# A change to a kernel

A Trainium2 kernel in raw Bass. Each change is traced through the code before it is run; then its result is given, and at the end why.

## The inputs

From the reference program:

~~~python
kernel_name = 'mk_lm_tower_d1_tok_ids256_r4_cce5fc'
~~~

The reference program's inputs, by name, type and shape:

~~~text
x: int32 [128, 128]
L0_tok_emb_table: float32 [129, 64]
L0_tok_W_in: float32 [64, 64]
L0_tok_b_oah: float32 [64]
L0_attn_w_qkv: float32 [768, 64]
L0_attn_w_out: float32 [64, 256]
L0_attn_b_out: float32 [64]
L0_ffn_gamma: float32 [64]
L0_ffn_beta: float32 [64]
L0_ffn_Wr: float32 [64, 8]
L0_ffn_br: float32 [8]
L0_ffn_W1: float32 [8, 64, 128]
L0_ffn_b1: float32 [8, 128]
L0_ffn_W2: float32 [8, 128, 64]
L0_ffn_b2: float32 [8, 64]
~~~

## The kernel

This version passes the check below. Parts that the changes do not touch are left out, as marked.

~~~python
from contextlib import ExitStack
import concourse.bass as bass
from concourse import mybir
F32 = mybir.dt.float32
F32R = mybir.dt.float32r
BF16 = mybir.dt.bfloat16
I32 = mybir.dt.int32
ALU = mybir.AluOpType
ACT = mybir.ActivationFunctionType
AX = mybir.AxisListType
B, T, C = 128, 128, 64
HEADS, DH = 4, 64
E, H = 8, 128
GB = 4
NG = B // GB
GT = GB * T
VROWS = T + 1
ROW = 3 * C // 2 + C
SCALE = DH ** -0.5
EPS_LN = 1e-5
EPS_NRM = 1e-12
BIG = 3.0e38
def live(unit, count=NG):
    return not isinstance(unit, int) or 0 <= unit < count
def at(k, *steps):
    return isinstance(k, int) and k in steps
def ge(eng, sem, value):
    if not isinstance(value, int) or value > 0:
        eng.wait_ge(sem, value)
def build_program(nc, x, emb_ext, w_in_t, b_oah, w_qkv, w_out_t, b_out, gamma, beta, w_r, b_r,
                  w1, b1_t, w2, b2, out):
    with ExitStack() as ctx:
        def sb(name, shape, dt=F32):
            return ctx.enter_context(nc.sbuf_tensor(name, shape, dt))
        def ps(name):
            return ctx.enter_context(nc.psum_tensor(name, [128, 512], F32))
        def sem(name):
            return ctx.enter_context(nc.semaphore(name))
        def ring(name, shape, dt=F32, n=2):
            return [sb(f"{name}{i}", shape, dt) for i in range(n)]
# ... lines 41 to 44 left out
        minus_half = sb("minus_half", [128, GB])
# ... lines 46 to 51 left out
        emb_f = sb("emb_f", [128, 2, C])
        emb_rest = sb("emb_rest", [128, 2, C])
        emb_tab = sb("emb_tab", [128, 2, ROW])
        emb0 = sb("emb0", [1, C])
        emb0_sq = sb("emb0_sq", [1, C])
# ... lines 57 to 62 left out
        m_hi = sb("m_hi", [128, HEADS * C], F32R)
        m_lo = sb("m_lo", [128, HEADS * C], F32R)
        n_hi = sb("n_hi", [128, HEADS * C], F32R)
        n_lo = sb("n_lo", [128, HEADS * C], F32R)
        w1_f = sb("w1_f", [128, E, H])
        w1_hi = sb("w1_hi", [128, E, H], F32R)
        w1_lo = sb("w1_lo", [128, E, H], F32R)
        b1_sb = sb("b1_sb", [H, E])
        w2_sb = sb("w2_sb", [H, E, C])
        b2_diag = sb("b2_diag", [GB * E, GB * C])
        wr_f = sb("wr_f", [128, E])
        wr_split = sb("wr_split", [128, 2, E], F32R)
        br_bc = sb("br_bc", [128, E])
        gamma2 = sb("gamma2", [128, 1])
        beta2 = sb("beta2", [128, 1])
        descend = sb("descend", [128, GB, E])
# ... lines 79 to 99 left out
        xdiag = ring("xdiag", [128, GB, 2, T])
# ... lines 101 to 115 left out
        top2 = ring("top2", [T, GB])
        eq = ring("eq", [T, GB, E])
        rank = ring("rank", [T, GB, E])
        best = ring("best", [T, GB])
        hot1 = ring("hot1", [T, GB, E])
        hot2 = ring("hot2", [T, GB, E])
        rest = ring("rest", [T, GB, E])
        gap = ring("gap", [T, GB])
        th = ring("th", [T, GB])
        half = sb("half", [T, GB])
        whalf = ring("whalf", [T, GB])
        wfirst = ring("wfirst", [T, GB])
        hdif = ring("hdif", [T, GB, E])
        hmul = ring("hmul", [T, GB, E])
        wfull = ring("wfull", [T, GB, E])
        wT = ring("wT", [GB * E, T])
        hT = ring("hT", [H, E, GT])
        base = ring("base", [T, GB, C])
        prod = ring("prod", [T, E, C])
        moe = ring("moe", [T, GB, C])
        yout = ring("yout", [T, GB, C])
        table = nc.dram_tensor("table", (256, ROW), F32, kind="Internal").ap()
        S = [ps("psS0"), ps("psS1")]
        PT = [ps("psT0"), ps("psT1")]
        O = [ps("psO0"), ps("psO1")]
        M = [ps("psM0"), ps("psM1")]
        s_ld_x, s_ld_emb, s_ld_att, s_ld_ffn = (sem(n) for n in ("ld_x", "ld_emb", "ld_att", "ld_ffn"))
        s_const, s_zero, s_one = sem("const"), sem("zero"), sem("one")
        s_causal = sem("causal_done")
        s_xflt, s_xT, s_keyT, s_len, s_start, s_startf = (sem(n) for n in ("xflt", "xTd", "keyT", "len", "start", "startf"))
        s_emb, s_table, s_e0, s_n0, s_nrm0 = (sem(n) for n in ("emb", "tabled", "e0", "n0", "nrm0d"))
        s_fold, s_split, s_w1 = sem("fold"), sem("split"), sem("w1split")
        s_b2z, s_w_in_zero = sem("b2z"), sem("w_in_zero")
        s_ids = [sem("ids_a"), sem("ids_b")]
        s_rows = [sem("rows_a"), sem("rows_b")]
        (s_rel, pe_n2, s_n2, s_n2g, s_rn, pe_p1, s_p1s, pe_o1, s_cnt, s_rcnt, s_h0, s_h, s_hsum, s_nmean,
         s_xc, s_sq, s_vsum, s_var, s_rstd, s_xn, s_base_h) = (
            sem(f"a_{n}") for n in ("rel", "pe_n2", "n2", "n2g", "rn", "pe_p1", "p1s", "pe_o1", "cnt", "rcnt", "h0",
                                    "h", "hsum", "nmean", "xc", "sq", "vsum", "var", "rstd", "xn", "base_h"))
        (pe_d, s_xdiag, s_xhi, s_xs, pe_z, s_z, pe_u01, pe_u23, s_u01, s_u23) = (
            sem(f"a_{n}") for n in ("pe_d", "xdiag", "xhi", "xs", "pe_z", "z", "pe_u01", "pe_u23", "u01", "u23"))
        (pe_dots, s_nmax, s_exp, pe_t, s_pt, pe_v, s_rden, s_on, s_attn, s_h1) = (
# ... lines 158 to 172 left out
        LOOP_A = (4, 30)
        LOOP_B = (4, 32)
        HALVES = (0, 64)
        FFN_LOADED = 16 * (11 + GB)
        L, Y, Dp, Lg, Wb = S, O, M[1], M[0], PT[0]
        def steps(step, first, end):
            for k in range(first, end):
                step(k, k % 2)
        def looped(eng, step, loop):
            with eng.Fori(loop[0] // 2, loop[1] // 2) as i:
                step(2 * i, 0)
                step(2 * i + 1, 1)
        def sweeps(eng, attention_step, expert_step, handover):
            steps(attention_step, 0, LOOP_A[0])
            looped(eng, attention_step, LOOP_A)
            steps(attention_step, LOOP_A[1], NG + 3)
            handover()
            steps(expert_step, 2, LOOP_B[0])
            looped(eng, expert_step, LOOP_B)
            steps(expert_step, LOOP_B[1], NG + 3)
        @block.sync
        def _(sp):
            sp.dma_start(x_int[:], x).then_inc(s_ld_x, 16)
            sp.dma_start(emb_f[:], emb_ext.rearrange("(c p) n -> p c n", p=128)).then_inc(s_ld_emb, 16)
            sp.dma_start(emb0[:], emb_ext[T:T + 1, :]).then_inc(s_ld_emb, 16)
            for d in range(2):
                sp.dma_start(qkv[:, :, d, :], w_qkv.rearrange("(c e) d -> e c d", e=DH)).then_inc(s_ld_att, 16)
            sp.dma_start(wo[:], w_out_t.rearrange("(h e) o -> e h o", e=DH)).then_inc(s_ld_att, 16)
            sp.wait_ge(s_w_in_zero, 1)
            for d in range(2):
                sp.dma_start(w_in_diag[d * C:d * C + C, d], w_in_t).then_inc(s_ld_att, 16)
            sp.dma_start(b_oah_bc[:], b_oah.partition_broadcast(128)).then_inc(s_ld_att, 16)
            sp.dma_start(b_out_bc[:], b_out.partition_broadcast(128)).then_inc(s_ld_att, 16)
            sp.wait_ge(s_emb, 1)
            sp.dma_start(table.rearrange("(c p) n -> p c n", p=128), emb_tab[:]).then_inc(s_table, 16)
            sp.wait_ge(s_table, 16)
            sp.wait_ge(s_start, 1)
            def step(k, par):
                ge(sp, s_rel, k - 1)
                sp.dma_start(ids[par][:], ids_flat[bass.ds(k * GT, GT)].partition_broadcast(128)) \
                  .then_inc(s_ids[par], 16)
                ge(sp, pe_p1, k - 1)
                for b in range(GB):
                    first = sp.value_load(start_i[0:1, bass.ds(k * GB + b, 1)], min_val=0, max_val=T)
                    sp.dma_start(pe_rows[par][:, b, :], table[bass.ds(first, T), :]).then_inc(s_rows[par], 16)
            steps(step, 0, 2)
            looped(sp, step, (2, NG))
            def store(k, par):
                ge(sp, b_final, k + 1)
                sp.dma_start(out[bass.ds(k * GB, GB)].rearrange("b t c -> t b c"), yout[par][:]) \
                  .then_inc(s_store[par], 16)
            steps(store, 0, 2)
            looped(sp, store, (2, NG))
            for par in range(2):
                sp.wait_ge(s_store[par], 16 * NG // 2)
        @block.gpsimd
        def _(pool):
            pool.memset(ident[:], 0.0).then_inc(s_zero, 1)
            pool.memset(causal[:], 1.0).then_inc(s_one, 1)
            pool.wait_ge(s_zero, 1)
            pool.affine_select(out=ident[:], in_=ident[:], compare_op=ALU.not_equal, fill=1.0, base=0,
                               pattern=[[-1, 128]], channel_multiplier=1).then_inc(s_const, 1)
            pool.wait_ge(s_one, 1)
            pool.affine_select(out=causal[:], in_=causal[:], compare_op=ALU.is_ge, fill=0.0, base=0,
                               pattern=[[-1, T]], channel_multiplier=1).then_inc(s_causal, 1)
            pool.memset(b2_diag[:], 0.0).then_inc(s_b2z, 1)
            pool.dma_start(w1_f[0:C], w1.rearrange("e d h -> d e h")).then_inc(s_ld_ffn, 16)
            pool.dma_start(w1_f[C:128], w1.rearrange("e d h -> d e h")).then_inc(s_ld_ffn, 16)
            pool.dma_start(b1_sb[:], b1_t).then_inc(s_ld_ffn, 16)
            pool.dma_start(w2_sb[:], w2.rearrange("e h c -> h e c")).then_inc(s_ld_ffn, 16)
            pool.dma_start(br_bc[:], b_r.partition_broadcast(128)).then_inc(s_ld_ffn, 16)
            for d in range(2):
                pool.dma_start(wr_f[d * C:d * C + C], w_r).then_inc(s_ld_ffn, 16)
                pool.dma_start(gamma2[d * C:d * C + C], gamma.unsqueeze(1)).then_inc(s_ld_ffn, 16)
                pool.dma_start(beta2[d * C:d * C + C], beta.unsqueeze(1)).then_inc(s_ld_ffn, 16)
            pool.wait_ge(s_b2z, 1)
            for b in range(GB):
                pool.dma_start(b2_diag[b * E:b * E + E, b * C:b * C + C], b2).then_inc(s_ld_ffn, 16)
            pool.wait_ge(s_split, 1)
            pool.wait_ge(s_ld_att, 112)
            def add_pair(m_attn, col, par):
                ge(pool, s_on, 2 * m_attn + 2)
                ge(pool, s_attn, m_attn - 1)
                pool.tensor_tensor(heads2[par][:], onorm[par][:, :, 0:2, :], onorm[par][:, :, 2:4, :], ALU.add) \
                    .then_inc(s_heads2, 1)
                pool.wait_ge(s_heads2, m_attn + 1)
                ge(pool, s_h1, m_attn - 1)
                pool.tensor_tensor(attn[par][:], heads2[par][:, :, 0, :], heads2[par][:, :, 1, :], ALU.add) \
                    .then_inc(s_attn, 1)
                pool.wait_ge(s_attn, m_attn + 1)
                dst = resid[:, bass.ds(col, 2), :]
                pool.tensor_tensor(dst, dst, attn[par][:], ALU.add).then_inc(s_h1, 1)
            def mask_columns(k, par):
                ge(pool, pe_n2, k - 1)
                pool.tensor_copy(maskg[par][:], maskT[:, bass.ds(k * GB, GB)]).then_inc(s_maskg, 1)
            pool.wait_ge(s_keyT, 1)
            mask_columns(0, 0)
            def squares(k, par):
                if at(k, 0):
                    pool.wait_ge(s_xn, NG)
                pool.wait_ge(b_nmean, k + 1)
                ge(pool, b_xn, k - 1)
                pool.tensor_tensor(xc[par][:], resid[:, bass.ds(k * GB, GB), :],
                                   nmean[par][:].unsqueeze(2).broadcast_to([T, GB, C]), ALU.add).then_inc(b_xc, 1)
                ge(pool, b_vsum, k - 1)
                pool.wait_ge(b_xc, k + 1)
                pool.tensor_tensor(sq[par][:], xc[par][:], xc[par][:], ALU.mult).then_inc(b_sq, 1)
            def inverse_deviation(k, par):
                pool.wait_ge(b_var, k + 1)
                pool.tensor_tensor(rstd[par][:], var[par][:], minus_half[:], ALU.pow).then_inc(b_rstd, 1)
            def step(k, par):
                a = k - 2
                if live(k):
                    ge(pool, s_p1s, k - 1)
                    pool.wait_ge(s_n2g, k + 1)
                    pool.tensor_tensor(rn[par][:], n2g[par][:], minus_half[:, 0:GB // 2], ALU.pow).then_inc(s_rn, 1)
                if live(k + 1):
                    mask_columns(k + 1, 1 - par)
                if live(a - 1):
                    ge(pool, s_base_h, a)
                    add_pair(2 * (a - 1), (a - 1) * GB, 0)
                if live(k):
                    pool.wait_ge(s_h0, k + 1)
                    ge(pool, s_hsum, k - 1)
                    ge(pool, s_base_h, k - 1)
                    pool.tensor_tensor(hcur[par][:], h0[par][:], b_oah_bc[:].unsqueeze(1).broadcast_to([T, GB, C]),
                                       ALU.add).then_inc(s_h, 1)
                    pool.wait_ge(s_h, k + 1)
                    pool.tensor_tensor(resid[:, bass.ds(k * GB, GB), :], hcur[par][:],
                                       b_out_bc[:].unsqueeze(1).broadcast_to([T, GB, C]), ALU.add).then_inc(s_base_h, 1)
                    pool.wait_ge(s_nmean, k + 1)
                    ge(pool, s_xn, k - 1)
                    pool.tensor_tensor(xc[par][:], hcur[par][:], nmean[par][:].unsqueeze(2).broadcast_to([T, GB, C]),
                                       ALU.add).then_inc(s_xc, 1)
                    ge(pool, s_vsum, k - 1)
                    pool.wait_ge(s_xc, k + 1)
                    pool.tensor_tensor(sq[par][:], xc[par][:], xc[par][:], ALU.mult).then_inc(s_sq, 1)
                if live(k):
                    pool.wait_ge(s_var, k + 1)
                    pool.tensor_tensor(rstd[par][:], var[par][:], minus_half[:], ALU.pow).then_inc(s_rstd, 1)
                if at(k, NG, NG + 1):
                    squares(k - NG, par)
                    inverse_deviation(k - NG, par)
                if live(a - 1):
                    add_pair(2 * (a - 1) + 1, (a - 1) * GB + 2, 1)
            def expert_step(k, par):
# ... lines 319 to 321 left out
                if live(k - 2):
                    g = k - 2
                    pool.wait_ge(b_th, g + 1)
                    pool.tensor_tensor(whalf[par][:], th[par][:], half[:], ALU.mult).then_inc(b_whalf, 1)
                    pool.wait_ge(b_whalf, g + 1)
                    ge(pool, b_hmul, g - 1)
                    pool.tensor_tensor(wfirst[par][:], whalf[par][:], half[:], ALU.add).then_inc(b_wfirst, 1)
                    pool.wait_ge(b_hot2, g + 1)
                    pool.tensor_tensor(hdif[par][:], hot1[par][:], hot2[par][:], ALU.subtract).then_inc(b_hdif, 1)
                    pool.wait_ge(b_hdif, g + 1)
                    pool.wait_ge(b_wfirst, g + 1)
                    pool.tensor_tensor(hmul[par][:], hdif[par][:],
                                       wfirst[par][:].unsqueeze(2).broadcast_to([T, GB, E]), ALU.mult).then_inc(b_hmul, 1)
                    ge(pool, b_prod, 4 * (g - 1))
                    ge(pool, bpe_wT, g - 1)
                    pool.wait_ge(b_hmul, g + 1)
                    pool.tensor_tensor(wfull[par][:], hmul[par][:], hot2[par][:], ALU.add).then_inc(b_w, 1)
                if live(k):
                    inverse_deviation(k, par)
                if live(k - 3):
# ... lines 342 to 344 left out
                    ge(pool, s_store[opp], 8 * (g - opp))
                    pool.tensor_tensor(yout[opp][:], moe[opp][:], base[opp][:], ALU.add).then_inc(b_final, 1)
            def handover():
                pass
            sweeps(pool, step, expert_step, handover)
        @block.tensor
        def _(pe):
            pe.wait_ge(s_const, 1)
            pe.wait_ge(s_xflt, 1)
            pe.transpose(M[0][:, 0:B], x_flt[:], ident[:]).then_inc(s_xT, 1)
            pe.wait_ge(s_keyT, 2)
            pe.matmul(M[1][0:1, 0:B], ones_col[:], maskT[:], start=True, stop=True).then_inc(s_len, 1)
            pe.wait_ge(s_startf, 1)
            pe.wait_ge(s_e0, 1)
            starts = start_f[:].rearrange("o (m d) -> o d m", d=2)
            for d in range(2):
                last = pe.matmul(O[0][d * C:d * C + C, 0:B // 2], emb0_sq[:], starts[:, d], start=True, stop=True)
            last.then_inc(s_n0, 1)
            pe.wait_ge(s_ld_att, 112)
            for h in range(HEADS):
                pe.matmul(S[0][:, h * C:h * C + C], qkv[:, h, :, :], qkv[:, HEADS + h, 0, :], start=True, stop=True)
            for h in range(HEADS):
                last = pe.matmul(S[1][:, h * C:h * C + C], qkv[:, 2 * HEADS + h, :, :], wo[:, h, :],
                                 start=True, stop=True)
            last.then_inc(s_fold, 1)
            pe.wait_ge(s_split, 1)
            pe.wait_ge(s_nrm0, 1)
            pe.wait_ge(s_keyT, 3)
            pe.wait_ge(s_ld_ffn, FFN_LOADED)
            pe.wait_ge(s_w1, 2)
            def dots(s, b, par, a):
                q = b % 2
                if b == 0:
                    ge(pe, s_z, a + 1)
                ge(pe, s_exp, s - 1)
                for p in range(2):
                    last = pe.matmul(S[q][:, 2 * p * T:2 * p * T + 2 * T], z[p][par][:, b * T:b * T + T],
                                     xdiag[par][:, b, :, :], start=True, stop=True)
                last.then_inc(pe_dots, 1)
            def turn(s, q):
                ge(pe, s_exp, s + 1)
                ge(pe, s_pt, s - 1)
                for h in range(HEADS):
                    last = pe.transpose(PT[q][:, h * T:h * T + T], prob[q][:, h, :], ident[:])
                last.then_inc(pe_t, 1)
# ... lines 390 to 401 left out
            def turn_x(g, r):
                if at(g, 0):
                    pe.wait_ge(s_u01, NG)
                pe.wait_ge(b_xn, g + 1)
                ge(pe, b_xT, g)
                for i in range(GB):
                    last = pe.transpose(Dp[:, i * T:i * T + T], xn[r][:, i, :, :], ident[:])
                last.then_inc(bpe_d, 1)
            def logits(g, r):
                if at(g, 0):
                    pe.wait_ge(s_u23, NG)
                pe.wait_ge(b_xs, g + 1)
                ge(pe, b_lg, g)
                for i in range(GB):
                    last = pe.matmul(Lg[:, i * 2 * E:(i + 1) * 2 * E], xs2[r][:, i * T:i * T + T], wr_split[:],
                                     start=True, stop=True)
                last.then_inc(bpe_lg, 1)
            def step(k, par):
                a, opp = k - 2, 1 - par
                if live(a):
                    dots(4 * a, 0, par, a)
# ... lines 423 to 461 left out
                        last = pe.matmul(M[0][:, m * 2 * C:(m + 1) * 2 * C], p1s[par][:, m * T:m * T + T], w_in_diag[:],
                                         start=True, stop=True)
                    last.then_inc(pe_o1, 1)
                if live(a - 1):
                    weigh(4 * a - 1, 3, opp, a - 1)
                if live(a):
                    dots(4 * a + 2, 2, par, a)
                    turn(4 * a + 1, 1)
                if live(k - 1):
                    pe.wait_ge(s_xs, k)
                    pe.wait_ge(s_xdiag, k)
                    ge(pe, s_h0, k + 1 if live(k) else 0)
                    for p in range(2):
                        bank = M[1 - p]
                        pe.matmul(bank[:], m_hi[:, p * 2 * C:(p + 1) * 2 * C], xs[opp][:], start=True, stop=False)
                        last = pe.matmul(bank[:], m_lo[:, p * 2 * C:(p + 1) * 2 * C], xs[opp][:], start=False, stop=True)
                    last.then_inc(pe_z, 1)
                if live(a):
                    weigh(4 * a, 0, par, a)
# ... lines 481 to 497 left out
            def expert_step(k, par):
                opp = 1 - par
                for b in range(GB):
                    for e in (2 * b, 2 * b + 1):
                        if live(k - 2):
# ... lines 503 to 506 left out
                            pe.matmul(L[e % 2][:], w1_hi[:, e, :], xs2[par][:], start=True, stop=False)
                            pe.matmul(L[e % 2][:], w1_lo[:, e, :], xs2[par][:], start=False, stop=True).then_inc(bpe_l1, 1)
                    if b == 1 and live(k - 1):
                        turn_x(k - 1, opp)
# ... lines 511 to 527 left out
                    if b == 3 and live(k - 2):
                        pe.wait_ge(b_wT, k - 1)
                        pe.matmul(Wb[:, 0:GB * C], wT[par][:], b2_diag[:], start=True, stop=True).then_inc(bpe_yb, 1)
            def handover():
                pe.wait_ge(s_exp, B)
                pe.wait_ge(s_pt, B)
                pe.wait_ge(s_on, B)
            sweeps(pe, step, expert_step, handover)
        @block.scalar
        def _(act):
            def exps(s, q):
                ge(act, s_nmax, s + 1)
                ge(act, pe_t, s - 1)
                for h in range(HEADS):
                    last = act.activation(prob[q][:, h, :], S[q][:, h * T:h * T + T], ACT.Exp, bias=nmax[q][:, h:h + 1])
                last.then_inc(s_exp, 1)
            def take_turned(s, q):
                ge(act, pe_t, s + 1)
                ge(act, pe_v, s - 1)
                act.copy(probT[q][:], PT[q][:].rearrange("p (h i) -> p h i", h=HEADS)).then_inc(s_pt, 1)
            act.wait_ge(s_split, 1)
            act.wait_ge(s_ld_ffn, FFN_LOADED)
            def scale_x(g, r):
                act.wait_ge(bpe_d, g + 1)
                ge(act, b_xs, g - 1)
                act.activation(xT[r][:], Dp[:], ACT.Identity, scale=gamma2[:], bias=beta2[:]).then_inc(b_xT, 1)
            def step(k, par):
                a, opp = k - 2, 1 - par
                if live(a):
                    exps(4 * a, 0)
                if live(a - 1):
                    take_turned(4 * a - 1, 1)
                if live(k - 1):
                    act.wait_ge(pe_d, k)
                    ge(act, pe_dots, 4 * (k - 2))
                    ge(act, s_xs, k - 2)
                    src = M[1][:].rearrange("p (b t) -> p b t", b=GB)
                    act.copy(xdiag[opp][0:C, :, 0, :], src[0:C])
                    act.copy(xdiag[opp][C:128, :, 1, :], src[C:128]).then_inc(s_xdiag, 1)
                if at(k, NG + 1):
                    scale_x(0, opp)
                if live(a):
                    exps(4 * a + 1, 1)
                if live(a):
                    take_turned(4 * a, 0)
                if live(a):
                    exps(4 * a + 2, 0)
                if live(k - 1):
                    act.wait_ge(pe_z, k)
                    ge(act, pe_dots, 4 * (k - 2))
                    act.copy(z[0][opp][:], M[1][:])
                    act.copy(z[1][opp][:], M[0][:]).then_inc(s_z, 1)
                if live(a):
                    take_turned(4 * a + 1, 1)
                if live(a):
                    exps(4 * a + 3, 1)
                if live(k - 1):
                    act.wait_ge(pe_u01, k)
                    ge(act, pe_v, 4 * (k - 2))
                    act.copy(u[opp][:, 0:2, :, 0:C], M[1][:].rearrange("p (b h c) -> p b h c", b=2, h=HEADS)) \
                       .then_inc(s_u01, 1)
                    act.wait_ge(pe_u23, k)
                    act.copy(u[opp][:, 2:4, :, 0:C], M[0][:].rearrange("p (b h c) -> p b h c", b=2, h=HEADS)) \
                       .then_inc(s_u23, 1)
                if live(a):
                    take_turned(4 * a + 2, 0)
            def expert_step(k, par):
                opp = 1 - par
                for e in range(E):
                    if live(k - 2):
                        g, n = k - 2, 8 * (k - 2) + e
                        act.wait_ge(bpe_l1, n + 1)
                        if e % 2 == 0:
                            ge(act, bpe_y, 4 * (g - 1))
                        act.activation(hT[par][:, e, :], L[e % 2][:], ACT.Gelu, bias=b1_sb[:, e:e + 1]).then_inc(b_gelu, 1)
                    if e == 2 and live(k - 1):
                        scale_x(k - 1, opp)
# ... lines 605 to 613 left out
            def handover():
                pass
            sweeps(act, step, expert_step, handover)
        @block.vector
        def _(dve):
            dve.memset(ones_col[:], 1.0)
            dve.memset(ones_bf[:], 1.0)
            dve.memset(minus_half[:], -0.5)
            dve.memset(w_in_diag[:], 0.0).then_inc(s_w_in_zero, 1)
            dve.memset(half[:], 0.5)
            dve.memset(emb_tab[:], 0.0)
            for r in range(2):
                dve.memset(xdiag[r][:], 0.0)
                dve.memset(u[r][:, :, :, C:C + 1], 1.0)
            for w in (m_lo, n_lo):
                dve.memset(w[C:128].bitcast(F32), 0.0)
            dve.memset(w1_lo[C:128].bitcast(F32), 0.0)
            dve.memset(wr_split[C:128, 1].bitcast(F32), 0.0)
            for e in range(E):
                dve.memset(descend[:, :, e:e + 1], float(E - e))
            dve.wait_ge(s_ld_x, 16)
            dve.tensor_copy(x_flt[:], x_int[:]).then_inc(s_xflt, 1)
            dve.wait_ge(s_xT, 1)
            dve.tensor_scalar(maskT[:], M[0][:, 0:B], 0.0, None, ALU.not_equal).then_inc(s_keyT, 1)
            dve.tensor_scalar(key[:], M[0][:, 0:B], 0.0, -0.5, ALU.is_equal, ALU.mult).then_inc(s_keyT, 1)
            dve.wait_ge(s_keyT, 2)
            dve.tensor_tensor(key[:], key[:], M[0][:, 0:B], ALU.add).then_inc(s_keyT, 1)
            dve.wait_ge(s_len, 1)
            dve.tensor_scalar(start_f[:], M[1][0:1, 0:B], -1.0, float(T), ALU.mult, ALU.add).then_inc(s_startf, 1)
            dve.wait_ge(s_startf, 1)
            dve.tensor_copy(start_i[:], start_f[:]).then_inc(s_start, 1)
            chain = s_emb_chain = sem("emb_chain")
            dve.wait_ge(s_ld_emb, 32)
            dve.tensor_tensor(emb0_sq[:], emb0[:], emb0[:], ALU.mult).then_inc(s_e0, 1)
            parts = emb_tab[:].bitcast(BF16)
            dve.tensor_copy(parts[:, :, 0:C], emb_f[:]).then_inc(chain, 1)
            dve.tensor_tensor(emb_tab[:, :, 3 * C // 2:ROW], emb_f[:], emb_f[:], ALU.mult)
            dve.wait_ge(chain, 1)
            dve.tensor_tensor(emb_rest[:], emb_f[:], parts[:, :, 0:C], ALU.subtract).then_inc(chain, 1)
            dve.wait_ge(chain, 2)
            dve.tensor_copy(parts[:, :, C:2 * C], emb_rest[:]).then_inc(chain, 1)
            dve.wait_ge(chain, 3)
            dve.tensor_tensor(emb_rest[:], emb_rest[:], parts[:, :, C:2 * C], ALU.subtract).then_inc(chain, 1)
            dve.wait_ge(chain, 4)
            dve.tensor_copy(parts[:, :, 2 * C:3 * C], emb_rest[:]).then_inc(s_emb, 1)
            dve.wait_ge(s_n0, 1)
            dve.tensor_copy(nrm0[:], O[0][:, 0:B // 2]).then_inc(s_nrm0, 1)
            dve.wait_ge(s_fold, 1)
            dve.tensor_scalar(m_hi[:], S[0][:, 0:HEADS * C], SCALE, None, ALU.mult)
            dve.tensor_copy(n_hi[:], S[1][:, 0:HEADS * C]).then_inc(chain, 1)
            dve.wait_ge(chain, 5)
            dve.scalar_tensor_tensor(m_lo[0:C], S[0][0:C, 0:HEADS * C], SCALE, m_hi[0:C].bitcast(F32), ALU.mult, ALU.subtract)
            dve.tensor_tensor(n_lo[0:C], S[1][0:C, 0:HEADS * C], n_hi[0:C].bitcast(F32), ALU.subtract).then_inc(s_split, 1)
            def relation(k, par):
                dve.wait_ge(s_ids[par], 8 * (k - par) + 16)
                ge(dve, pe_o1, k - 1)
                for b in range(GB):
                    last = dve.scalar_tensor_tensor(rel[par][:, b, :], ids[par][:, b * T:b * T + T],
                                                    key[:, bass.ds(k * GB + b, 1)], causal[:], ALU.is_equal, ALU.mult)
                last.then_inc(s_rel, 1)
            def maxima(s, q):
                ge(dve, pe_dots, s + 1)
                ge(dve, s_exp, s - 1)
                dve.tensor_reduce(nmax[q][:], S[q][:].rearrange("p (h j) -> p h j", h=HEADS), AX.X, ALU.max,
                                  negate=True).then_inc(s_nmax, 1)
            def sums(s, b):
                q = b % 2
                ge(dve, pe_v, s + 1)
                ge(dve, s_on, s - 1)
                src = O[q][:, 0:HEADS * (C + 1)].rearrange("p (h c) -> p h c", h=HEADS)
                dve.reciprocal(rden[q][:], src[:, :, C]).then_inc(s_rden, 1)
            def divide(s, b, freed):
                q, m, half = b % 2, b // 2, b % 2
                src = O[q][:, 0:HEADS * (C + 1)].rearrange("p (h c) -> p h c", h=HEADS)
                if half == 0:
                    ge(dve, s_heads2, freed)
                ge(dve, s_rden, s + 1)
                dve.tensor_tensor(onorm[m][:, half], src[:, :, 0:C], rden[q][:].unsqueeze(2).broadcast_to([T, HEADS, C]),
                                  ALU.mult).then_inc(s_on, 1)
            def bcast(t, n):
                return t[:].unsqueeze(2).broadcast_to([T, GB, n])
            def route_logits(g, r):
                dve.wait_ge(bpe_lg, g + 1)
                ge(dve, b_lg, g)
                parts = Lg[:, 0:2 * GB * E].rearrange("p (b w e) -> p b w e", b=GB, w=2)
                dve.tensor_tensor(lg_part[:], parts[:, :, 1, :], br_bc[:].unsqueeze(1).broadcast_to([T, GB, E]), ALU.add) \
                   .then_inc(b_lg_part, 1)
            def route_logits_sum(g, r):
                ge(dve, b_rest, g - 1)
                dve.wait_ge(b_lg_part, g + 1)
                parts = Lg[:, 0:2 * GB * E].rearrange("p (b w e) -> p b w e", b=GB, w=2)
                dve.tensor_tensor(lg[r][:], lg_part[:], parts[:, :, 0, :], ALU.add).then_inc(b_lg, 1)
            def route_top(g, r):
                ge(dve, b_gap, g - 1)
                dve.wait_ge(b_lg, g + 1)
                dve.tensor_reduce(top[r][:], lg[r][:], AX.X, ALU.max).then_inc(b_top, 1)
            def route_equal(g, r):
                ge(dve, b_rank2, g - 1)
                dve.wait_ge(b_top, g + 1)
                dve.tensor_tensor(eq[r][:], lg[r][:], bcast(top[r], E), ALU.is_equal).then_inc(b_eq, 1)
            def route_rank(g, r):
                ge(dve, b_hot2, g - 1)
                dve.wait_ge(b_eq, g + 1)
                dve.tensor_tensor(rank[r][:], eq[r][:], descend[:], ALU.mult).then_inc(b_rank, 1)
            def route_best(g, r):
                dve.wait_ge(b_rank, g + 1)
                dve.tensor_reduce(best[r][:], rank[r][:], AX.X, ALU.max).then_inc(b_best, 1)
            def route_hot(g, r):
                ge(dve, b_hdif, g - 1)
                dve.wait_ge(b_best, g + 1)
                dve.tensor_tensor(hot1[r][:], rank[r][:], bcast(best[r], E), ALU.is_equal).then_inc(b_hot1, 1)
            def route_rest(g, r):
                ge(dve, b_eq2, g - 1)
                dve.wait_ge(b_hot1, g + 1)
                dve.scalar_tensor_tensor(rest[r][:], hot1[r][:], -BIG, lg[r][:], ALU.mult, ALU.add).then_inc(b_rest, 1)
            def route_top2(g, r):
                dve.wait_ge(b_rest, g + 1)
                dve.tensor_reduce(top2[r][:], rest[r][:], AX.X, ALU.max).then_inc(b_top2, 1)
            def route_equal2(g, r):
                dve.wait_ge(b_top2, g + 1)
                dve.tensor_tensor(eq[r][:], rest[r][:], bcast(top2[r], E), ALU.is_equal).then_inc(b_eq2, 1)
                ge(dve, b_th, g - 1)
                dve.tensor_tensor(gap[r][:], top[r][:], top2[r][:], ALU.subtract).then_inc(b_gap, 1)
            def route_rank2(g, r):
                dve.wait_ge(b_eq2, g + 1)
                dve.tensor_tensor(rank[r][:], eq[r][:], descend[:], ALU.mult).then_inc(b_rank2, 1)
            def route_best2(g, r):
                dve.wait_ge(b_rank2, g + 1)
                dve.tensor_reduce(best[r][:], rank[r][:], AX.X, ALU.max).then_inc(b_best2, 1)
            def route_hot2(g, r):
                ge(dve, b_w, g - 1)
                dve.wait_ge(b_best2, g + 1)
                dve.tensor_tensor(hot2[r][:], rank[r][:], bcast(best[r], E), ALU.is_equal).then_inc(b_hot2, 1)
            def mix(g, b, r):
                s, q = 4 * g + b, b % 2
                dve.wait_ge(bpe_y, s + 1)
                dve.wait_ge(b_w, g + 1)
                ge(dve, b_moe, s - 1)
                dve.tensor_tensor(prod[q][:], Y[q][:].rearrange("p (e c) -> p e c", e=E),
                                  wfull[r][:, b, :].unsqueeze(2).broadcast_to([T, E, C]), ALU.mult).then_inc(b_prod, 1)
            def mix_sum(g, b, r):
                s, q = 4 * g + b, b % 2
                if b == 0:
                    ge(dve, b_final, g - 1)
                dve.wait_ge(b_prod, s + 1)
                dve.tensor_reduce(moe[r][:, b, :], prod[q][:].rearrange("p e c -> p c e"), AX.X, ALU.add) \
                   .then_inc(b_moe, 1)
            def ln_sum(k, par):
                if at(k, 0):
                    dve.wait_ge(s_rstd, NG)
                    dve.wait_ge(pe_d, NG)
                dve.wait_ge(s_h1, 2 * (k + 1) if isinstance(k, int) else 2 * k + 2)
                ge(dve, b_nmean, k - 1)
                dve.tensor_reduce(hsum[par][:], resid[:, bass.ds(k * GB, GB), :], AX.X, ALU.add).then_inc(b_hsum, 1)
            def ln_mean(k, par):
                ge(dve, b_xc, k - 1)
                dve.wait_ge(b_hsum, k + 1)
                dve.tensor_scalar(nmean[par][:], hsum[par][:], -1.0 / C, None, ALU.mult).then_inc(b_nmean, 1)
            def ln_square_sum(k, par):
                dve.wait_ge(b_sq, k + 1)
                ge(dve, b_var, k - 1)
                dve.tensor_reduce(vsum[par][:], sq[par][:], AX.X, ALU.add).then_inc(b_vsum, 1)
            def ln_variance(k, par):
                ge(dve, b_rstd, k - 1)
                dve.wait_ge(b_vsum, k + 1)
                dve.tensor_scalar(var[par][:], vsum[par][:], (1.0 + EPS_LN) / C, EPS_LN ** 2, ALU.mult, ALU.add) \
                   .then_inc(b_var, 1)
            def ln_normalise(k, par):
                dve.wait_ge(b_rstd, k + 1)
                ge(dve, bpe_d, k - 1)
                dve.tensor_tensor(xn[par][:], xc[par][:].unsqueeze(2).broadcast_to([T, GB, 2, C]),
                                  rstd[par][:].unsqueeze(2).unsqueeze(3).broadcast_to([T, GB, 2, C]),
                                  ALU.mult).then_inc(b_xn, 1)
            def x_high(g, r):
                dve.wait_ge(b_xT, g + 1)
                ge(dve, bpe_l1, 8 * (g - 1))
                dve.tensor_copy(xs2[r][:], xT[r][:]).then_inc(b_xhi, 1)
            def x_low(g, r):
                dve.wait_ge(b_xhi, g + 1)
                dve.tensor_tensor(xs2[r][C:128], xT[r][C:128], xs2[r][C:128].bitcast(F32), ALU.subtract).then_inc(b_xs, 1)
            dve.wait_ge(s_causal, 1)
            dve.wait_ge(s_keyT, 3)
            relation(0, 0)
            dve.wait_ge(s_ld_ffn, FFN_LOADED)
            dve.tensor_copy(wr_split[:, 0], wr_f[:])
            dve.tensor_copy(w1_hi[:], w1_f[:]).then_inc(s_w1, 1)
            dve.wait_ge(s_w1, 1)
            dve.tensor_tensor(wr_split[0:C, 1], wr_f[0:C], wr_split[0:C, 0].bitcast(F32), ALU.subtract)
            dve.tensor_tensor(w1_lo[0:C], w1_f[0:C], w1_hi[0:C].bitcast(F32), ALU.subtract).then_inc(s_w1, 1)
            def step(k, par):
                a, opp = k - 2, 1 - par
                if live(a):
                    maxima(4 * a, 0)
                if live(k):
                    dve.wait_ge(pe_n2, k + 1)
                    dve.tensor_tensor(n2[par][:], M[1][:, 0:GB // 2], nrm0[:, bass.ds(k * (GB // 2), GB // 2)], ALU.add) \
                       .then_inc(s_n2, 1)
                if live(a - 1):
                    sums(4 * a - 3, 1)
                if live(k):
                    ge(dve, s_rn, k - 1)
                    dve.wait_ge(s_n2, k + 1)
                    dve.tensor_scalar(n2g[par][:], n2[par][:], EPS_NRM ** 2, None, ALU.max).then_inc(s_n2g, 1)
                if live(a - 1):
                    divide(4 * a - 3, 1, 0)
# ... lines 819 to 821 left out
                if live(k):
# ... lines 823 to 825 left out
                    dve.tensor_tensor(p1s[par][:].rearrange("p (m t) -> p m t", m=GB // 2),
                                      M[0][:, 0:GB // 2 * T].rearrange("p (m t) -> p m t", m=GB // 2),
                                      rn[par][:].unsqueeze(2).broadcast_to([128, GB // 2, T]), ALU.mult).then_inc(s_p1s, 1)
                if live(a):
                    maxima(4 * a + 1, 1)
                if live(k - 1):
                    dve.wait_ge(s_xdiag, k)
                    ge(dve, pe_u23, k - 2)
                    xs_v = xs[opp][:].rearrange("p (b t) -> p b t", b=GB)
                    dve.tensor_copy(xs_v[C:128], xdiag[opp][C:128, :, 1, :]).then_inc(s_xhi, 1)
                    dve.tensor_copy(xs_v[0:C], xdiag[opp][0:C, :, 0, :])
                    dve.wait_ge(s_xhi, k)
                    dve.tensor_tensor(xs_v[C:128], xdiag[opp][C:128, :, 1, :], xs_v[C:128].bitcast(F32),
                                      ALU.subtract).then_inc(s_xs, 1)
                if at(k, NG + 1):
                    x_high(0, opp)
                    x_low(0, opp)
                if live(k):
                    dve.wait_ge(pe_o1, k + 1)
                    ge(dve, s_rcnt, k - 1)
                    dve.tensor_scalar(cnt[par][:], M[0][:, GB * C:GB * C + GB], 1.0, None, ALU.max).then_inc(s_cnt, 1)
                if live(a - 1):
                    sums(4 * a - 1, 3)
                if live(k):
# ... lines 850 to 854 left out
                    dve.tensor_tensor(h0[par][:], M[0][:, 0:GB * C].rearrange("p (b c) -> p b c", b=GB),
                                      rcnt[par][:].unsqueeze(2).broadcast_to([T, GB, C]), ALU.mult).then_inc(s_h0, 1)
                if live(a - 1):
                    divide(4 * a - 1, 3, 0)
                if live(a):
                    maxima(4 * a + 2, 0)
                if live(k):
                    dve.wait_ge(s_h, k + 1)
                    ge(dve, s_nmean, k - 1)
                    dve.tensor_reduce(hsum[par][:], hcur[par][:], AX.X, ALU.add).then_inc(s_hsum, 1)
                if live(k):
                    ge(dve, s_xc, k - 1)
                    dve.wait_ge(s_hsum, k + 1)
                    dve.tensor_scalar(nmean[par][:], hsum[par][:], -1.0 / C, None, ALU.mult).then_inc(s_nmean, 1)
                if at(k, NG, NG + 1):
                    ln_sum(k - NG, par)
# ... lines 871 to 879 left out
                    route_logits_sum(0, opp)
                if at(k, NG, NG + 1):
                    ln_square_sum(k - NG, par)
                    ln_variance(k - NG, par)
                if at(k, NG + 1):
                    for stage in (route_top, route_equal, route_rank, route_best, route_hot):
                        stage(0, opp)
                if at(k, NG, NG + 1):
                    ln_normalise(k - NG, par)
                if live(k):
                    dve.wait_ge(s_sq, k + 1)
                    ge(dve, s_var, k - 1)
                    dve.tensor_reduce(vsum[par][:], sq[par][:], AX.X, ALU.add).then_inc(s_vsum, 1)
                    ge(dve, s_rstd, k - 1)
                    dve.wait_ge(s_vsum, k + 1)
                    dve.tensor_scalar(var[par][:], vsum[par][:], 1.0 / C, EPS_LN, ALU.mult, ALU.add).then_inc(s_var, 1)
                if live(k + 1):
                    relation(k + 1, opp)
                if live(k):
                    ge(dve, pe_d, k - 1)
                    dve.wait_ge(s_rstd, k + 1)
                    dve.tensor_tensor(xn[par][:], xc[par][:].unsqueeze(2).broadcast_to([T, GB, 2, C]),
                                      rstd[par][:].unsqueeze(2).unsqueeze(3).broadcast_to([T, GB, 2, C]),
                                      ALU.mult).then_inc(s_xn, 1)
            def expert_step(k, par):
                opp = 1 - par
# ... lines 906 to 966 left out
            def handover():
                pass
            sweeps(dve, step, expert_step, handover)
def kernel(x, L0_tok_emb_table, L0_tok_W_in, L0_tok_b_oah, L0_attn_w_qkv, L0_attn_w_out, L0_attn_b_out,
# ... lines 971 to 984 left out
    args = [nc.dram_tensor(name, a.shape, mybir.dt.from_np(a.dtype), kind="ExternalInput").ap()
            for name, a in arrays.items()]
    out = nc.dram_tensor("out", (B, T, C), F32, kind="ExternalOutput").ap()
# ... lines 988 to 991 left out
~~~

## The check

Each version is built for the chip and then run in the instruction-level simulator with its race detector on. The run must end, and the outputs must be finite and agree with the reference within bounds. A version can fail by a data race, a semaphore race, a deadlock, NaN or inf, wrong values, a read of memory that it has not written, or a refusal by the build. The simulator fills memory that was never written with NaN and refuses most reads of bytes that still belong to an earlier tile.

## Change 1, to the kernel above

~~~diff
--- before.py
+++ after.py
@@ -122,6 +122,7 @@
         rest = ring("rest", [T, GB, E])
         gap = ring("gap", [T, GB])
         th = ring("th", [T, GB])
+        warm = sb("warm", [128, 1])
         half = sb("half", [T, GB])
         whalf = ring("whalf", [T, GB])
         wfirst = ring("wfirst", [T, GB])
@@ -145,6 +146,7 @@
         s_xflt, s_xT, s_keyT, s_len, s_start, s_startf = (sem(n) for n in ("xflt", "xTd", "keyT", "len", "start", "startf"))
         s_emb, s_table, s_e0, s_n0, s_nrm0 = (sem(n) for n in ("emb", "tabled", "e0", "n0", "nrm0d"))
         s_fold, s_split, s_w1 = sem("fold"), sem("split"), sem("w1split")
+        s_fixed, s_emb_chain, s_split_hi = sem("fixed"), sem("emb_chain"), sem("split_hi")
         s_b2z, s_w_in_zero = sem("b2z"), sem("w_in_zero")
         s_ids = [sem("ids_a"), sem("ids_b")]
         s_rows = [sem("rows_a"), sem("rows_b")]
@@ -236,19 +238,17 @@
             pool.affine_select(out=causal[:], in_=causal[:], compare_op=ALU.is_ge, fill=0.0, base=0,
                                pattern=[[-1, T]], channel_multiplier=1).then_inc(s_causal, 1)
             pool.memset(b2_diag[:], 0.0).then_inc(s_b2z, 1)
-            pool.dma_start(w1_f[0:C], w1.rearrange("e d h -> d e h")).then_inc(s_ld_ffn, 16)
-            pool.dma_start(w1_f[C:128], w1.rearrange("e d h -> d e h")).then_inc(s_ld_ffn, 16)
-            pool.dma_start(b1_sb[:], b1_t).then_inc(s_ld_ffn, 16)
-            pool.dma_start(w2_sb[:], w2.rearrange("e h c -> h e c")).then_inc(s_ld_ffn, 16)
-            pool.dma_start(br_bc[:], b_r.partition_broadcast(128)).then_inc(s_ld_ffn, 16)
-            for d in range(2):
-                pool.dma_start(wr_f[d * C:d * C + C], w_r).then_inc(s_ld_ffn, 16)
-                pool.dma_start(gamma2[d * C:d * C + C], gamma.unsqueeze(1)).then_inc(s_ld_ffn, 16)
-                pool.dma_start(beta2[d * C:d * C + C], beta.unsqueeze(1)).then_inc(s_ld_ffn, 16)
-            pool.wait_ge(s_b2z, 1)
-            for b in range(GB):
-                pool.dma_start(b2_diag[b * E:b * E + E, b * C:b * C + C], b2).then_inc(s_ld_ffn, 16)
-            pool.wait_ge(s_split, 1)
+            for r in range(2):
+                pool.memset(xdiag[r][:], 0.0)
+                pool.memset(u[r][:, :, :, C:C + 1], 1.0)
+            for w in (m_lo, n_lo):
+                pool.memset(w[:].bitcast(F32), 0.0)
+            pool.memset(w1_lo[:].bitcast(F32), 0.0)
+            pool.memset(wr_split[:].bitcast(F32), 0.0)
+            for e in range(E):
+                last = pool.memset(descend[:, :, e:e + 1], float(E - e))
+            last.then_inc(s_fixed, 1)
+            pool.wait_ge(s_w_in_zero, 1)
             pool.wait_ge(s_ld_att, 112)
             def add_pair(m_attn, col, par):
                 ge(pool, s_on, 2 * m_attn + 2)
@@ -352,7 +352,7 @@
             pe.wait_ge(s_const, 1)
             pe.wait_ge(s_xflt, 1)
             pe.transpose(M[0][:, 0:B], x_flt[:], ident[:]).then_inc(s_xT, 1)
-            pe.wait_ge(s_keyT, 2)
+            pe.wait_ge(s_keyT, 1)
             pe.matmul(M[1][0:1, 0:B], ones_col[:], maskT[:], start=True, stop=True).then_inc(s_len, 1)
             pe.wait_ge(s_startf, 1)
             pe.wait_ge(s_e0, 1)
@@ -367,11 +367,9 @@
                 last = pe.matmul(S[1][:, h * C:h * C + C], qkv[:, 2 * HEADS + h, :, :], wo[:, h, :],
                                  start=True, stop=True)
             last.then_inc(s_fold, 1)
-            pe.wait_ge(s_split, 1)
             pe.wait_ge(s_nrm0, 1)
+            pe.wait_ge(s_fixed, 1)
             pe.wait_ge(s_keyT, 3)
-            pe.wait_ge(s_ld_ffn, FFN_LOADED)
-            pe.wait_ge(s_w1, 2)
             def dots(s, b, par, a):
                 q = b % 2
                 if b == 0:
@@ -410,6 +408,8 @@
             def logits(g, r):
                 if at(g, 0):
                     pe.wait_ge(s_u23, NG)
+                    pe.wait_ge(s_ld_ffn, FFN_LOADED)
+                    pe.wait_ge(s_w1, 2)
                 pe.wait_ge(b_xs, g + 1)
                 ge(pe, b_lg, g)
                 for i in range(GB):
@@ -468,6 +468,8 @@
                     dots(4 * a + 2, 2, par, a)
                     turn(4 * a + 1, 1)
                 if live(k - 1):
+                    if at(k, 1):
+                        pe.wait_ge(s_split, 1)
                     pe.wait_ge(s_xs, k)
                     pe.wait_ge(s_xdiag, k)
                     ge(pe, s_h0, k + 1 if live(k) else 0)
@@ -535,6 +537,22 @@
             sweeps(pe, step, expert_step, handover)
         @block.scalar
         def _(act):
+            act.wait_ge(s_w_in_zero, 1)
+            act.activation(warm[:], minus_half[:, 0:1], ACT.Exp)
+            act.wait_ge(s_table, 16)
+            act.dma_start(w1_f[0:C], w1.rearrange("e d h -> d e h")).then_inc(s_ld_ffn, 16)
+            act.dma_start(w1_f[C:128], w1.rearrange("e d h -> d e h")).then_inc(s_ld_ffn, 16)
+            act.dma_start(b1_sb[:], b1_t).then_inc(s_ld_ffn, 16)
+            act.dma_start(w2_sb[:], w2.rearrange("e h c -> h e c")).then_inc(s_ld_ffn, 16)
+            act.dma_start(br_bc[:], b_r.partition_broadcast(128)).then_inc(s_ld_ffn, 16)
+            for d in range(2):
+                act.dma_start(wr_f[d * C:d * C + C], w_r).then_inc(s_ld_ffn, 16)
+                act.dma_start(gamma2[d * C:d * C + C], gamma.unsqueeze(1)).then_inc(s_ld_ffn, 16)
+                act.dma_start(beta2[d * C:d * C + C], beta.unsqueeze(1)).then_inc(s_ld_ffn, 16)
+            act.wait_ge(s_b2z, 1)
+            for b in range(GB):
+                act.dma_start(b2_diag[b * E:b * E + E, b * C:b * C + C], b2).then_inc(s_ld_ffn, 16)
+            act.wait_ge(s_fixed, 1)
             def exps(s, q):
                 ge(act, s_nmax, s + 1)
                 ge(act, pe_t, s - 1)
@@ -545,9 +563,9 @@
                 ge(act, pe_t, s + 1)
                 ge(act, pe_v, s - 1)
                 act.copy(probT[q][:], PT[q][:].rearrange("p (h i) -> p h i", h=HEADS)).then_inc(s_pt, 1)
-            act.wait_ge(s_split, 1)
-            act.wait_ge(s_ld_ffn, FFN_LOADED)
             def scale_x(g, r):
+                if at(g, 0):
+                    act.wait_ge(s_ld_ffn, FFN_LOADED)
                 act.wait_ge(bpe_d, g + 1)
                 ge(act, b_xs, g - 1)
                 act.activation(xT[r][:], Dp[:], ACT.Identity, scale=gamma2[:], bias=beta2[:]).then_inc(b_xT, 1)
@@ -621,49 +639,32 @@
             dve.memset(minus_half[:], -0.5)
             dve.memset(w_in_diag[:], 0.0).then_inc(s_w_in_zero, 1)
             dve.memset(half[:], 0.5)
-            dve.memset(emb_tab[:], 0.0)
-            for r in range(2):
-                dve.memset(xdiag[r][:], 0.0)
-                dve.memset(u[r][:, :, :, C:C + 1], 1.0)
-            for w in (m_lo, n_lo):
-                dve.memset(w[C:128].bitcast(F32), 0.0)
-            dve.memset(w1_lo[C:128].bitcast(F32), 0.0)
-            dve.memset(wr_split[C:128, 1].bitcast(F32), 0.0)
-            for e in range(E):
-                dve.memset(descend[:, :, e:e + 1], float(E - e))
             dve.wait_ge(s_ld_x, 16)
             dve.tensor_copy(x_flt[:], x_int[:]).then_inc(s_xflt, 1)
+            dve.wait_ge(s_ld_emb, 32)
+            parts = emb_tab[:].bitcast(BF16)
+            dve.tensor_copy(parts[:, :, 0:C], emb_f[:]).then_inc(s_emb_chain, 1)
+            dve.tensor_tensor(emb_tab[:, :, 3 * C // 2:ROW], emb_f[:], emb_f[:], ALU.mult)
+            dve.wait_ge(s_emb_chain, 1)
+            dve.tensor_tensor(emb_rest[:], emb_f[:], parts[:, :, 0:C], ALU.subtract).then_inc(s_emb_chain, 1)
+            dve.tensor_tensor(emb0_sq[:], emb0[:], emb0[:], ALU.mult).then_inc(s_e0, 1)
+            dve.wait_ge(s_emb_chain, 2)
+            dve.tensor_copy(parts[:, :, C:2 * C], emb_rest[:]).then_inc(s_emb_chain, 1)
             dve.wait_ge(s_xT, 1)
             dve.tensor_scalar(maskT[:], M[0][:, 0:B], 0.0, None, ALU.not_equal).then_inc(s_keyT, 1)
+            dve.wait_ge(s_emb_chain, 3)
+            dve.tensor_tensor(emb_rest[:], emb_rest[:], parts[:, :, C:2 * C], ALU.subtract).then_inc(s_emb_chain, 1)
             dve.tensor_scalar(key[:], M[0][:, 0:B], 0.0, -0.5, ALU.is_equal, ALU.mult).then_inc(s_keyT, 1)
+            dve.wait_ge(s_emb_chain, 4)
+            dve.tensor_copy(parts[:, :, 2 * C:3 * C], emb_rest[:]).then_inc(s_emb, 1)
+            dve.wait_ge(s_len, 1)
+            dve.tensor_scalar(start_f[:], M[1][0:1, 0:B], -1.0, float(T), ALU.mult, ALU.add).then_inc(s_startf, 1)
             dve.wait_ge(s_keyT, 2)
             dve.tensor_tensor(key[:], key[:], M[0][:, 0:B], ALU.add).then_inc(s_keyT, 1)
-            dve.wait_ge(s_len, 1)
-            dve.tensor_scalar(start_f[:], M[1][0:1, 0:B], -1.0, float(T), ALU.mult, ALU.add).then_inc(s_startf, 1)
             dve.wait_ge(s_startf, 1)
             dve.tensor_copy(start_i[:], start_f[:]).then_inc(s_start, 1)
-            chain = s_emb_chain = sem("emb_chain")
-            dve.wait_ge(s_ld_emb, 32)
-            dve.tensor_tensor(emb0_sq[:], emb0[:], emb0[:], ALU.mult).then_inc(s_e0, 1)
-            parts = emb_tab[:].bitcast(BF16)
-            dve.tensor_copy(parts[:, :, 0:C], emb_f[:]).then_inc(chain, 1)
-            dve.tensor_tensor(emb_tab[:, :, 3 * C // 2:ROW], emb_f[:], emb_f[:], ALU.mult)
-            dve.wait_ge(chain, 1)
-            dve.tensor_tensor(emb_rest[:], emb_f[:], parts[:, :, 0:C], ALU.subtract).then_inc(chain, 1)
-            dve.wait_ge(chain, 2)
-            dve.tensor_copy(parts[:, :, C:2 * C], emb_rest[:]).then_inc(chain, 1)
-            dve.wait_ge(chain, 3)
-            dve.tensor_tensor(emb_rest[:], emb_rest[:], parts[:, :, C:2 * C], ALU.subtract).then_inc(chain, 1)
-            dve.wait_ge(chain, 4)
-            dve.tensor_copy(parts[:, :, 2 * C:3 * C], emb_rest[:]).then_inc(s_emb, 1)
             dve.wait_ge(s_n0, 1)
             dve.tensor_copy(nrm0[:], O[0][:, 0:B // 2]).then_inc(s_nrm0, 1)
-            dve.wait_ge(s_fold, 1)
-            dve.tensor_scalar(m_hi[:], S[0][:, 0:HEADS * C], SCALE, None, ALU.mult)
-            dve.tensor_copy(n_hi[:], S[1][:, 0:HEADS * C]).then_inc(chain, 1)
-            dve.wait_ge(chain, 5)
-            dve.scalar_tensor_tensor(m_lo[0:C], S[0][0:C, 0:HEADS * C], SCALE, m_hi[0:C].bitcast(F32), ALU.mult, ALU.subtract)
-            dve.tensor_tensor(n_lo[0:C], S[1][0:C, 0:HEADS * C], n_hi[0:C].bitcast(F32), ALU.subtract).then_inc(s_split, 1)
             def relation(k, par):
                 dve.wait_ge(s_ids[par], 8 * (k - par) + 16)
                 ge(dve, pe_o1, k - 1)
@@ -794,12 +795,20 @@
             dve.wait_ge(s_causal, 1)
             dve.wait_ge(s_keyT, 3)
             relation(0, 0)
-            dve.wait_ge(s_ld_ffn, FFN_LOADED)
-            dve.tensor_copy(wr_split[:, 0], wr_f[:])
-            dve.tensor_copy(w1_hi[:], w1_f[:]).then_inc(s_w1, 1)
-            dve.wait_ge(s_w1, 1)
-            dve.tensor_tensor(wr_split[0:C, 1], wr_f[0:C], wr_split[0:C, 0].bitcast(F32), ALU.subtract)
-            dve.tensor_tensor(w1_lo[0:C], w1_f[0:C], w1_hi[0:C].bitcast(F32), ALU.subtract).then_inc(s_w1, 1)
+            dve.wait_ge(s_fixed, 1)
+            dve.wait_ge(s_fold, 1)
+            dve.tensor_scalar(m_hi[:], S[0][:, 0:HEADS * C], SCALE, None, ALU.mult)
+            dve.tensor_copy(n_hi[:], S[1][:, 0:HEADS * C]).then_inc(s_split_hi, 1)
+            dve.wait_ge(s_split_hi, 1)
+            dve.scalar_tensor_tensor(m_lo[0:C], S[0][0:C, 0:HEADS * C], SCALE, m_hi[0:C].bitcast(F32), ALU.mult, ALU.subtract)
+            dve.tensor_tensor(n_lo[0:C], S[1][0:C, 0:HEADS * C], n_hi[0:C].bitcast(F32), ALU.subtract).then_inc(s_split, 1)
+            def split_expert_weights():
+                dve.wait_ge(s_ld_ffn, FFN_LOADED)
+                dve.tensor_copy(wr_split[:, 0], wr_f[:])
+                dve.tensor_copy(w1_hi[:], w1_f[:]).then_inc(s_w1, 1)
+                dve.wait_ge(s_w1, 1)
+                dve.tensor_tensor(wr_split[0:C, 1], wr_f[0:C], wr_split[0:C, 0].bitcast(F32), ALU.subtract)
+                dve.tensor_tensor(w1_lo[0:C], w1_f[0:C], w1_hi[0:C].bitcast(F32), ALU.subtract).then_inc(s_w1, 1)
             def step(k, par):
                 a, opp = k - 2, 1 - par
                 if live(a):
@@ -886,6 +895,8 @@
                         stage(0, opp)
                 if at(k, NG, NG + 1):
                     ln_normalise(k - NG, par)
+                if at(k, 1):
+                    split_expert_weights()
                 if live(k):
                     dve.wait_ge(s_sq, k + 1)
                     ge(dve, s_var, k - 1)
~~~

### Trace

1. Hunks in order.
 - New SBUF `warm` [128, 1].
 - New `s_fixed`, `s_split_hi`; `s_emb_chain` is created earlier and no longer in the vector block.
 - Pool loses the 15 `s_ld_ffn` DMAs and the `s_split` wait. It gains memsets of `xdiag`, the ones column of `u`, `m_lo`, `n_lo`, `w1_lo`, `wr_split`, `descend`, and a wait on `s_w_in_zero`.
 - PE: `s_keyT` 2 becomes 1 before the length matmul. The waits on `s_split`, `s_ld_ffn`, `s_w1` move into `at(k, 1)` and `logits`, and `s_fixed` is added.
 - ACT: a warm Exp, a wait on `s_table`, the 15 DMAs, a wait on `s_fixed`. The `FFN_LOADED` wait moves into `scale_x`.
 - DVE: memsets removed, embedding chain interleaved with the key work, fold split moved after `relation(0, 0)`, expert split moved to step 1.

2. Is every byte of `emb_tab` still written without `dve.memset(emb_tab[:], 0.0)`? ROW = 96 + 64 = 160 fp32. The bf16 view gets columns 0:64, 64:128, 128:192, which is fp32 0:96. The square writes `3 * C // 2:ROW` = 96:160. All 160 columns on both chunks are covered before `s_emb` fires on the last copy. The square carries no increment but precedes that copy on VectorE's FIFO, so it finishes earlier.

3. Embedding chain counts: the first copy gives 1, the first subtraction 2, the second copy 3, the in-place subtraction 4. Each consumer waits for 1, 2, 3, 4 in turn. The in-place subtraction on `emb_rest` is held by 3, hence after the copy reading it; the last copy is held by 4. `maskT` and `key` operations between them touch other bytes.

4. Does PE at `s_keyT` 1 read anything unready? The matmul reads `maskT`, whose producer makes the count 1, and `ones_col`, an earlier DVE memset. It writes M[1] while DVE may still read M[0] for `key`: two banks, so no collision. M[0] is not rewritten before `pe.wait_ge(s_keyT, 3)`, which comes after the last M[0] read by the `key` add. M[1] is read for `start_f` before `s_startf`, which PE awaits.

5. Cycle check on the preamble. DVE: `s_ld_x`, `s_ld_emb`, `s_xT` (PE needs `s_xflt`, already issued), `s_len` (PE needs `s_keyT` 1, already issued), then `s_n0`. PE needs `s_startf` and `s_e0`, both issued before DVE blocks on `s_n0`. SP needs `s_emb` for the table and `s_start` for rows; DVE gives both without SP beyond its first loads. `s_ld_att` reaches 16·(2+1+2+1+1) = 112, and its `s_w_in_zero` wait is met early. DVE then needs `s_ids[0]`, `s_fixed` (Pool waits for nothing late before it) and `s_fold` (PE issues it before waiting for `s_nrm0`). No loop closes.

6. Pool memsets against later writers. `m_lo` and `n_lo` are cleared over all 128 partitions, while DVE writes [0:C]; DVE waits for `s_fixed` first. `wr_split` is cleared entirely and rewritten in `split_expert_weights`, later on DVE than that wait; `w1_lo` likewise. ACT writes `xdiag` and `u` after its own `s_fixed` wait. PE reads them after its wait. The increment sits on the final `descend` memset only. Does it cover earlier ones? The Trainium skill's GPSIMD engine reference says each Q7 core starts N+1 after finishing its share of N, and completion joins all eight cores, so it does. All targets are SBUF, legal for Pool.

7. Does the late `s_split` wait let PE overwrite S or read unready `m_hi`? DVE reads S[0] and S[1] for the split. PE next writes S in `dots`, first at k = 2 (a = 0). The wait at k = 1 stands ahead of it, immediately before the printed first `m_hi` matmul. `n_lo` increments `s_split` after `m_lo` on the same FIFO, covering both reads. k = 1 lies in `steps(…, 0, 4)`, an integer, so `at` is true. Lines 423–461 and 481–497 are left out; ACT takes z at `pe_z` before u at `pe_u01`, so the n operands are expected after the z matmul. O[0] is protected by the retained `s_nrm0`.

8. Split data hazard: `m_hi` then `n_hi` with `s_split_hi` 1, wait 1, then both lows. Same dependency as the old chain value 5.

9. Expert loads: 5 + 6 + 4 = 15 DMAs, 240 = 16·(11 + 4). DMAs from ACT are hardware-generated and plain; the printed destinations are F32, with no accumulation. `b2_diag` DMAs wait for `s_b2z`. Only ACT increments `s_ld_ffn` now, and every wait is for the full total.

10. Consumers of those loads. DVE waits at k = 1 in `split_expert_weights`, ahead of any `br_bc` use in routing. ACT waits in `scale_x(0, …)`, called with integer 0 at NG + 1, ahead of `b1_sb` in the expert sweep. PE waits in `logits` at g = 0 for loads and `s_w1` = 2, ahead of expert matmuls reading `w1_hi`, `w2_sb`, `b2_diag`, if its left-out call takes integer 0 as its existing `at(g, 0)` wait requires. At DVE k = 1 the wait depends on ACT's DMA issue, which precedes ACT's steps and needs only `s_table`, `s_b2z`: no cycle.

11. Waits dropped from Pool with `s_split`: `minus_half` is first read by `rn`'s pow. Its memset precedes `w_in_diag`'s, whose increment Pool now awaits. `half` is set after that increment, yet Pool reads it only in `expert_step`, after DVE results such as `s_n2g`, which follow it in FIFO. `maskT` is held by `s_keyT` 1, and the biases by `s_ld_att` 112.

12. ACT's warm activation reads `minus_half` after `s_w_in_zero`; exp(-0.5) is finite and nobody reads `warm`. `ones_bf` precedes every `s_keyT` increment, so PE is covered. SBUF growth is 4 bytes per partition before padding; two semaphores are net new.

13. Weighing: no fault followed from the printed lines. The riskiest access is PE's S and `m_hi` use without the early barrier, closed by `pe.wait_ge(s_split, 1)` at k = 1; next is Pool's pow on `minus_half`, closed by `pool.wait_ge(s_w_in_zero, 1)`. The forecast is a pass, with residual doubt in the left-out PE lines.

Verdict before the run: it passes the check (chance of passing: 86 in 100).

### Result

The version passed the check.

## Why change 1 passed

A near version failed with a data race:

~~~text
RaceCondition: Serialization hazard (Pool instruction with Q7 core 4 writing SBUF partitions 64-79 then Pool instruction with Q7 core 0 writing SBUF partitions 64-79): the earlier instruction is Pool instruction #14 and engine Pool is only synchronized with Pool instructions through #6 when the current instruction issues; two Q7 cores both reading, or both writing, the same 16 SBUF partitions at the same time can corrupt data and hang the Pool engine (seen on trn2 hardware). Make the Pool engine wait for the earlier instruction's completion before it issues the current one.
Earlier instruction:
[cut]
~~~

From that version to this one (the hunks that bear on the fault; 4 others are left out):

~~~diff
--- before.py
+++ after.py
@@ -243,7 +243,7 @@
                 pool.memset(u[r][:, :, :, C:C + 1], 1.0)
             for w in (m_lo, n_lo):
-                pool.memset(w[C:128].bitcast(F32), 0.0)
-            pool.memset(w1_lo[C:128].bitcast(F32), 0.0)
-            pool.memset(wr_split[C:128, 1].bitcast(F32), 0.0)
+                pool.memset(w[:].bitcast(F32), 0.0)
+            pool.memset(w1_lo[:].bitcast(F32), 0.0)
+            pool.memset(wr_split[:].bitcast(F32), 0.0)
             for e in range(E):
                 last = pool.memset(descend[:, :, e:e + 1], float(E - e))
@@ -795,4 +796,5 @@
             dve.wait_ge(s_keyT, 3)
             relation(0, 0)
+            dve.wait_ge(s_fixed, 1)
             dve.wait_ge(s_fold, 1)
             dve.tensor_scalar(m_hi[:], S[0][:, 0:HEADS * C], SCALE, None, ALU.mult)
~~~

The easiest place to break was the run of Pool memsets issued back to back with no wait between them, ending in `last.then_inc(s_fixed, 1)`. The rule comes from the message: two Q7 cores both writing the same 16 partitions at the same time are a hazard, and Pool must wait for the earlier instruction's completion. Cores are counted from the operand's start partition. In the near version `pool.memset(w[C:128].bitcast(F32), 0.0)` starts at partition 64, so core 0 writes 64-79, while a preceding memset starting at 0 gives those partitions to core 4. The message names that pair of cores; the likely pair is an `xdiag` or `u` memset and the first `w[C:128]` memset.

Here `pool.memset(w[:].bitcast(F32), 0.0)`, and the full `w1_lo` and `wr_split` forms, start at 0, so each core meets only its own partitions again and serves them in order. In the kernel before the change these memsets stood on VectorE, which has no Q7 cores.

Clearing all 128 rows now also touches rows 0:64 of `m_lo` and `n_lo`, which VectorE writes. `dve.wait_ge(s_fixed, 1)` now stands ahead of those writes. Leaving out only that wait is not run, and neither is a chip run.

The trace in hindsight. The forecast was right, but its reasons miss the main risk. Step 6 came nearest: it closed the full-height clears against VectorE's rows 0:64 through `s_fixed`, and rightly held that the `descend` increment covers the earlier memsets. It did not ask which Q7 core serves which partitions when start partitions differ. Step 13 then ranked PE's use of S and `m_hi` as riskiest, where the near run failed among Pool writes. One detail is false: step 10 says that ACT's DMA issue needs only `s_table` and `s_b2z`, but `act.wait_ge(s_w_in_zero, 1)` stands ahead of it too; VectorE gives that count among its first memsets, so the finding of no cycle holds. Steps 7 and 10 rested in part on left-out PE lines, the order of the n operands ("are expected after the z matmul") and the call of `logits`; the pass settles both for the simulator.

To carry over. When memsets move onto Pool and run without waits between them, compare the start partitions of neighbouring operands, since a different start gives the same partitions to another Q7 core. If a clear is widened to start at 0, check that writers of the added rows wait for it.
